# A change to a kernel

A Trainium2 kernel in Tile for eight cores. Each change is traced through the code before it is run; then its result is given, and at the end why.

## The inputs

From the reference program:

~~~python
kernel_name = 'mk_adaln_d1_jaxref_r8_604416'
~~~

The reference program's inputs, by name, type and shape, before any split over the cores:

~~~text
L0_attn_x: bfloat16 [32, 256, 128]
L0_attn_w_qkv: bfloat16 [384, 128]
L0_attn_b_qkv: bfloat16 [384]
L0_attn_w1_write: bfloat16 [64, 128]
L0_attn_w2_write: bfloat16 [64, 128]
L0_attn_w1_read: bfloat16 [64, 128]
L0_attn_w2_read: bfloat16 [64, 128]
L0_attn_w_out: bfloat16 [128, 128]
L0_attn_b_out: bfloat16 [128]
L0_attn_decay_logits: bfloat16 [16]
L0_attn_bias_scale: bfloat16 [16]
L0_ffn_Wg: bfloat16 [128, 8]
L0_ffn_W1: bfloat16 [8, 128, 256]
L0_ffn_W2: bfloat16 [8, 128, 256]
L0_ffn_W3: bfloat16 [8, 256, 128]
L0_c: bfloat16 [32, 128]
L0_wmod: bfloat16 [128, 768]
~~~

## The kernel

This version passes the check below.

~~~python
from concourse import mybir
import concourse.bass as bass
A = mybir.AluOpType
AF = mybir.ActivationFunctionType
AX = mybir.AxisListType
F = mybir.dt.float32
BF = mybir.dt.bfloat16
HF = mybir.dt.float16
SH = ("core_a", "core_b", "hbm")
def input_shard_spec():
    return {"L0_attn_x": (SH, None, None), "L0_c": (SH, None)}
def bcast(ap, axis, n):
    ap = ap.unsqueeze(axis)
    shape = list(ap.shape)
    shape[axis] = n
    return ap.to_broadcast(shape)
def kernel(tc, ins, outs):
    nc = tc.nc
    V, S, G, T = nc.vector, nc.scalar, nc.gpsimd, nc.tensor
    NB = 4
    x_d = ins["L0_attn_x"]
    out_v = outs[0].rearrange("(r b) (p n) d -> b p r (n d)", r=8, n=2)
    from contextlib import ExitStack
    with ExitStack() as es:
        cp = es.enter_context(tc.sbuf_pool(name="const", bufs=1))
        wk = es.enter_context(tc.sbuf_pool(name="work", bufs=2))
        big = es.enter_context(tc.sbuf_pool(name="big", bufs=3))
        dr = es.enter_context(tc.tile_pool(name="dram", bufs=1, space=bass.MemoryType.DRAM))
        x = cp.tile([128, NB, 2, 128], BF, name="x")
        def load_x(eng, b0, b1):
            eng.dma_start(out=x[:, b0:b1].rearrange("p b n d -> p b (n d)"), in_=x_d[b0:b1].rearrange("b (p n) d -> p b (n d)", n=2))
        c_sb = cp.tile([4, 128], BF, name="c_sb")
        wmod = cp.tile([128, 768], BF, name="wmod")
        wT = cp.tile([128, 6, 128], BF, name="wT")
        load_x(nc.sync, 0, 1)
        S.dma_start(out=c_sb[:], in_=ins["L0_c"][:, :])
        S.dma_start(out=wmod[:], in_=ins["L0_wmod"][:, :])
        nc.sync.dma_start_transpose(wT[:, 0:3, :].rearrange("p s o -> p (s o)").unsqueeze(1), ins["L0_attn_w_qkv"][:, :])
        for i, nm in enumerate(["w1_read", "w2_read", "w1_write", "w2_write"]):
            nc.sync.dma_start_transpose(wT[:, 3 + i // 2, 64 * (i % 2):64 * (i % 2) + 64].unsqueeze(1), ins["L0_attn_" + nm][:, :])
        S.preload_act_table_set("natural_log_exp_and_others")
        load_x(nc.sync, 1, 4)
        dl = cp.tile([128, 2, 16], BF, name="dl")
        nc.sync.dma_start(out=dl[:, 0, :], in_=ins["L0_attn_decay_logits"][:].partition_broadcast(128))
        nc.sync.dma_start(out=dl[:, 1, :], in_=ins["L0_attn_bias_scale"][:].partition_broadcast(128))
        bq = cp.tile([128, 384], BF, name="bq")
        G.memset(bq[:], 0.0)
        nc.sync.dma_start(out=bq[0:1, :], in_=ins["L0_attn_b_qkv"][:].unsqueeze(0))
        nc.sync.dma_start_transpose(wT[:, 5:6, :], ins["L0_attn_w_out"][:, :])
        bout = cp.tile([1, 128], BF, name="bout")
        nc.sync.dma_start(out=bout[:], in_=ins["L0_attn_b_out"][:].unsqueeze(0))
        wg = cp.tile([128, 8], BF, name="wg")
        nc.sync.dma_start(out=wg[:], in_=ins["L0_ffn_Wg"][:, :])
        w1 = cp.tile([128, 8, 256], BF, name="w1")
        w2 = cp.tile([128, 8, 256], BF, name="w2")
        w3 = cp.tile([128, 8, 2, 128], BF, name="w3")
        nc.sync.dma_start(out=w1[:], in_=ins["L0_ffn_W1"].rearrange("e d h -> d e h"))
        nc.sync.dma_start(out=w2[:], in_=ins["L0_ffn_W2"].rearrange("e d h -> d e h"))
        nc.sync.dma_start(out=w3[:].rearrange("p e k d -> p (e k) d"), in_=ins["L0_ffn_W3"].rearrange("e (k p) d -> p (e k) d", p=128))
        ident = cp.tile([128, 128], BF, name="ident")
        G.memset(ident[:], 1.0)
        G.affine_select(ident[:], ident[:], pattern=[[1, 128]], compare_op=A.is_equal, fill=0.0, base=0, channel_multiplier=-1)
        identh = cp.tile([128, 128], HF, name="identh")
        epst = cp.tile([128, 1], F, name="epst")
        V.memset(epst[:], 1e-5)
        row0 = cp.tile([128, 128], HF, name="row0")
        V.memset(row0[:], 0.0)
        V.memset(row0[0:1, :], 1.0)
        pos = cp.tile([128, 2], F, name="pos")
        G.iota(pos[:], pattern=[[128, 2]], base=-128, channel_multiplier=1, allow_small_or_imprecise_dtypes=True)
        qtok = [cp.tile([128, 2, 2112], BF, name=f"qtok{i}") for i in range(2)]
        ktok = [cp.tile([128, 2, 8, 128], BF, name=f"ktok{i}") for i in range(2)]
        K2 = [cp.tile([128, 8, 128], BF, name=f"K2_{i}") for i in range(2)]
        vtok = [cp.tile([128, 2, 16, 9], HF, name=f"vtok{b}") for b in range(NB)]
        hT = [cp.tile([128, 257], HF, name=f"hT{b}") for b in range(NB)]
        msk = cp.tile([128, 2, 64], BF, name="msk")
        G.memset(msk[:], 0.0)
        G.memset(msk[:, 1, 0:31], 1.0)
        G.affine_select(msk[:, 0, 0:31], msk[:, 0, 0:31], pattern=[[-4, 31]], compare_op=A.is_ge, fill=-1e36, base=-4, channel_multiplier=1)
        G.affine_select(msk[:, 1, 0:31], msk[:, 1, 0:31], pattern=[[-4, 31]], compare_op=A.is_ge, fill=0.0, base=-4, channel_multiplier=1)
        for j in range(4):
            G.affine_select(msk[:, 0, 31:63], msk[:, 0, 31:63], pattern=[[-4, 32]], compare_op=A.not_equal, fill=2.0 ** (-34 * (j - 2)), base=-j, channel_multiplier=1)
            G.affine_select(msk[:, 1, 31:63], msk[:, 1, 31:63], pattern=[[-4, 32]], compare_op=A.not_equal, fill=-2.0 ** (17 + 34 * (j - 2)), base=-j, channel_multiplier=1)
        def fill_tok(i):
            E = V if i == 0 else G
            E.memset(qtok[i][:].rearrange("p k x -> p (k x)").bitcast(F), 0.0)
            E.memset(ktok[i][:].rearrange("p k i x -> p (k i x)").bitcast(F), 0.0)
            for kb in range(2):
                V.tensor_copy(qtok[i][:, kb, 0:2048].rearrange("p (h x) -> p h x", x=128)[:, :, 64:128], bcast(msk[:, 0], 1, 16))
                V.tensor_copy(ktok[i][:, kb, :, 64:128], bcast(msk[:, 1], 1, 8))
        fill_tok(0)
        for i in range(2):
            V.memset(K2[i][64:128].rearrange("p i x -> p (i x)").bitcast(F), 0.0)
        for b in range(NB):
            G.memset(vtok[b][:, :, :, 8:9], 1.0)
            V.memset(hT[b][:, 0:1], 0.0)
        fill_tok(1)
        sel4 = cp.tile([4, 4, 128], F, name="sel4")
        G.memset(sel4[:], 1.0)
        G.affine_select(sel4[:], sel4[:], pattern=[[1, 4], [0, 128]], compare_op=A.is_equal, fill=0.0, base=0, channel_multiplier=-1)
        tieb = cp.tile([128, 8], F, name="tieb")
        G.iota(tieb[:], pattern=[[1, 8]], base=0, channel_multiplier=0, allow_small_or_imprecise_dtypes=True)
        gbo = cp.tile([128, NB, 128], HF, name="gbo")
        G.memset(gbo[:], 0.0)
        x1 = [cp.tile([128, 2, 128], F, name=f"x1_{b}") for b in range(NB)]
        h2T = [cp.tile([128, 256], HF, name=f"h2T{b}") for b in range(NB)]
        hw = [cp.tile([128, 8, 256], BF, name=f"hw{b}") for b in range(NB)]
        ys = [cp.tile([128, 256], BF, name=f"ys{b}") for b in range(NB)]
        ev = [cp.tile([128, 8, 256], BF, name=f"ev{b}") for b in range(NB)]
        gab = cp.tile([128, NB, 2, 128], F, name="gab")
        wo = cp.tile([128, NB, 128], HF, name="wo")
        mod = cp.tile([128, 6, 4], F, name="mod")
        wqkvT = cp.tile([128, 384], BF, name="wqkvT")
        wl = cp.tile([128, 2, 2, 6, 16], BF, name="wl")
        fac = cp.tile([128, 2, 2, 16], F, name="fac")
        wmf = cp.tile([128, 768], F, name="wmf")
        scT = cp.tile([128, 4], F, name="scT")
        with tc.psum_pool(name="psA", bufs=1) as ps:
            def mt(shape, dt, name, tag="p"):
                return ps.tile(shape, dt, name=name, tag=tag, bufs={"p": 2, "z": 1}[tag])
            def stats(src, mv, n):
                st = wk.tile([128, n, 6], F, name="st", bufs=3)
                for i in range(n):
                    V.bn_stats(st[:, i, :], src[:, i, :])
                    V.bn_aggr(mv[:, i, :], st[:, i, :])
            def rstd(mv, rs, nm):
                S.activation(rs, mv[:, :, 1], AF.Ln, bias=epst[:])
                S.activation(rs, rs, AF.Exp, scale=-0.5)
                V.scalar_tensor_tensor(nm, mv[:, :, 0], -1.0, rs, op0=A.mult, op1=A.mult)
            xn = [cp.tile([128, 2, 128], HF, name=f"xn{b}") for b in range(NB)]
            mv1 = cp.tile([128, NB, 2, 2], F, name="mv1")
            rs1 = cp.tile([128, NB, 2], F, name="rs1")
            nm1 = cp.tile([128, NB, 2], F, name="nm1")
            def norm1(b0, b1):
                for b in range(b0, b1):
                    stats(x[:, b], mv1[:, b], 2)
                rstd(mv1[:, b0:b1].rearrange("p b n s -> p (b n) s"), rs1[:, b0:b1].rearrange("p b n -> p (b n)"), nm1[:, b0:b1].rearrange("p b n -> p (b n)"))
                for b in range(b0, b1):
                    for n in range(2):
                        (V if b == 0 else G).tensor_scalar(xn[b][:, n, :], x[:, b, n, :], rs1[:, b, n:n + 1], nm1[:, b, n:n + 1], op0=A.mult, op1=A.add)
            norm1(0, 1)
            ctp = mt([128, 4], BF, "ctp")
            T.transpose(ctp[:], c_sb[:], ident[0:4, 0:4])
            ce = cp.tile([128, 4], F, name="ce")
            S.activation(ce[:], ctp[:], AF.Exp, scale=-1.0)
            V.tensor_scalar_add(ce[:], ce[:], 1.0)
            V.reciprocal(ce[:], ce[:])
            V.tensor_tensor(scT[:], ctp[:], ce[:], op=A.mult)
            S.copy(wmf[:, 0:256], wmod[:, 0:256])
            mp = mt([128, 6, 4], F, "mp", "z")
            for j in (0, 1):
                T.matmul(mp[:, j, :], lhsT=wmf[:, j * 128:(j + 1) * 128], rhs=scT[:], start=True, stop=True)
            V.tensor_copy(mod[:, 0, :], mp[:, 0, :])
            V.tensor_scalar_add(mod[:, 1, :], mp[:, 1, :], 1.0)
            V.tensor_scalar_mul(wqkvT[:, 0:128], wT[:, 0, :], 8 ** -0.5)
            V.tensor_copy(wqkvT[:, 128:384], wT[:, 1:3, :].rearrange("p a b -> p (a b)"))
            for rw in range(2):
                src = wT[:, 3 + rw, :].rearrange("p (w h c) -> p w c h", w=2, c=4)
                for w in range(2):
                    V.tensor_copy(wl[:, rw, w, 0:4, :], src[:, w])
                    V.tensor_copy(wl[:, rw, w, 4:6, :], src[:, w, 1:3, :])
            V.tensor_scalar_mul(bq[0:1, 0:128], bq[0:1, 0:128], 8 ** -0.5)
            lnd = cp.tile([128, 16], F, name="lnd")
            S.activation(lnd[:], dl[:, 0, :], AF.Exp, scale=-1.0)
            S.activation(lnd[:], lnd[:], AF.Ln, bias=1.0)
            arg = cp.tile([128, 2, 2, 16], F, name="arg")
            for kb in range(2):
                V.tensor_scalar(arg[:, kb, 0, :], lnd[:], pos[:, kb:kb + 1], -1.0, op0=A.mult, op1=A.mult)
                V.tensor_scalar(arg[:, kb, 1, :], lnd[:], pos[:, kb:kb + 1], None, op0=A.mult)
            S.activation(fac[:], arg[:], AF.Exp)
            V.tensor_tensor(fac[:, :, 0, :], fac[:, :, 0, :], bcast(dl[:, 1, :], 1, 2), op=A.mult)
            def late_setup():
                V.tensor_copy(identh[:], ident[:])
                V.tensor_scalar_mul(tieb[:], tieb[:], -1e-6)
                S.copy(wmf[:, 256:768], wmod[:, 256:768])
                yield
                for j in (3, 4):
                    T.matmul(mp[:, j, :], lhsT=wmf[:, j * 128:(j + 1) * 128], rhs=scT[:], start=True, stop=True)
                V.tensor_copy(mod[:, 3, :], mp[:, 3, :])
                V.tensor_scalar_add(mod[:, 4, :], mp[:, 4, :], 1.0)
                yield
                gp = mt([4, 2, 128], F, "gp", "z")
                for i, j in enumerate((2, 5)):
                    T.matmul(gp[:, i, :], lhsT=scT[:], rhs=wmf[:, j * 128:(j + 1) * 128], start=True, stop=True)
                gm = cp.tile([4, 2, 128], F, name="gm")
                gs = cp.tile([4, 2, 128], F, name="gs")
                gv = cp.tile([4, 2, 128], F, name="gv")
                V.tensor_scalar(gs[:], gp[:], 0.0, 2.0, op0=A.is_ge, op1=A.mult)
                V.tensor_copy(gv[:], gp[:])
                V.scalar_tensor_tensor(gm[:], gv[:], -1.0, gv[:], op0=A.mult, op1=A.max)
                V.tensor_scalar_max(gm[:], gm[:], 0.25)
                V.scalar_tensor_tensor(gm[:], gs[:], -1.0, gm[:], op0=A.add, op1=A.mult)
                yield
                for h in range(2):
                    gbp = mt([128, 2, 2, 128], F, "gbp", "z")
                    for b in range(2):
                        T.matmul(gbp[:, b].rearrange("p a d -> p (a d)"), lhsT=sel4[:, 2 * h + b, :], rhs=gm[:].rearrange("p a d -> p (a d)"), start=True, stop=True)
                    S.copy(gab[:, 2 * h:2 * h + 2], gbp[:])
                    yield
                G.tensor_tensor(gbo[0:1], gab[0:1, :, 0, :], bcast(bout[:], 1, NB), op=A.mult)
                G.tensor_tensor(wo[:], gab[:, :, 0, :], bcast(wT[:, 5, :], 1, NB), op=A.mult)
                yield
            res = {}
            def q_(v, o):
                return v[..., o:o + 8]
            def phase_p(b):
                E = V if b == 0 else G
                xp = mt([128, 256], F, "xp")
                xpv = xp[:].rearrange("p (q n) -> p n q", n=2)
                for n in range(2):
                    T.matmul(xpv[:, n, :], lhsT=xn[b][:, n, :], rhs=ident[:], start=True, stop=True)
                V.tensor_scalar(hT[b][:, 1:257], xp[:], mod[:, 1, b:b + 1], mod[:, 0, b:b + 1], op0=A.mult, op1=A.add)
                yield
                q, k, v = qtok[b % 2], ktok[b % 2], vtok[b]
                P = wk.tile([128, 2, 6, 2, 2, 16], BF, name="P")
                qkv = wk.tile([128, 2, 384], F, name="qkv")
                for kb in range(2):
                    cur = hT[b][:, 1 + 128 * kb:129 + 128 * kb]
                    prv = hT[b][:, 128 * kb:128 + 128 * kb]
                    pb = mt([128, 2, 6, 2, 16], F, "pb")
                    pbv = pb[:].rearrange("p w c r h -> p (w c) r h")
                    T.matmul(pbv[:, :, 0, :], lhsT=cur, rhs=wl[:, 0].rearrange("p w c h -> p (w c h)"), start=True, stop=True)
                    T.matmul(pbv[:, 6:12, 1, :], lhsT=cur, rhs=wl[:, 1, 1].rearrange("p c h -> p (c h)"), start=True, stop=True)
                    T.matmul(pbv[:, 0:6, 1, :], lhsT=prv, rhs=wl[:, 1, 0].rearrange("p c h -> p (c h)"), start=True, stop=True)
                    S.copy(P[:].rearrange("p w c k r h -> p (w c) k (r h)")[:, :, kb, :], pbv.rearrange("p w r h -> p w (r h)"))
                    pa = mt([128, 384], F, "pa")
                    T.matmul(pa[:], lhsT=cur, rhs=wqkvT[:], start=True, stop=False)
                    T.matmul(pa[:], lhsT=row0[:], rhs=bq[:], start=False, stop=True)
                    V.tensor_copy(qkv[:, kb, :], pa[:]) if kb == 0 else S.copy(qkv[:, kb, :], pa[:])
                    yield
                qf = qkv[:, :, 0:128].rearrange("p k (h e) -> p k h e", e=8)
                kf = qkv[:, :, 128:256].rearrange("p k (h e) -> p k h e", e=8)
                p1 = P[:, 0].rearrange("p c k r h -> p c (k r h)")
                p2 = P[:, 1].rearrange("p c k r h -> p c (k r h)")
                L = wk.tile([128, 6, 64], BF, name="L")
                Y = wk.tile([128, 6, 64], BF, name="Y")
                V.tensor_tensor(L[:, 0:3], bcast(p1[:, 0], 1, 3), p2[:, 1:4], op=A.mult)
                V.tensor_tensor(L[:, 3:6], p1[:, 2:5], p2[:, 3:6], op=A.mult)
                G.tensor_tensor(Y[:, 0:3], p1[:, 1:4], bcast(p2[:, 0], 1, 3), op=A.mult)
                E.tensor_tensor(Y[:, 3:6], p1[:, 3:6], p2[:, 2:5], op=A.mult)
                V.tensor_tensor(L[:], L[:], Y[:], op=A.subtract)
                E.tensor_tensor(Y[:], L[:], L[:], op=A.mult)
                qv = q[:].rearrange("p k (w y) -> p k w y", w=2)[:, :, :, 0:1024].rearrange("p k w (i x) -> p k w i x", x=128)
                kv = k[:, :, :, 0:64].rearrange("p k i (w x) -> p k w i x", w=2)
                q5 = qkv[:, :, 0:128].rearrange("p k (w i e) -> p k w i e", w=2, e=8)
                k5 = qkv[:, :, 128:256].rearrange("p k (w i e) -> p k w i e", w=2, e=8)
                for kb in range(2):
                    for r in range(2):
                        G.tensor_copy(q_(qv[:, kb], 8 * r), q5[:, kb])
                        G.tensor_copy(q_(kv[:, kb], 16 * r), k5[:, kb])
                    E.tensor_tensor(q_(qv[:, kb], 16), q5[:, kb], q_(qv[:, kb], 0), op=A.subtract)
                    E.tensor_tensor(q_(kv[:, kb], 8), k5[:, kb], q_(kv[:, kb], 0), op=A.subtract)
                ss = wk.tile([128, 64], F, name="ss")
                V.tensor_reduce(ss[:], Y[:].rearrange("p c m -> p m c"), axis=AX.X, op=A.add)
                V.tensor_scalar_max(ss[:], ss[:], 1e-24)
                S.activation(ss[:], ss[:], AF.Ln)
                S.activation(ss[:], ss[:], AF.Exp, scale=-0.5)
                g = wk.tile([128, 2, 2, 16], F, name="g")
                V.tensor_tensor(g[:].rearrange("p k r h -> p (k r h)"), ss[:], fac[:].rearrange("p k r h -> p (k r h)"), op=A.mult)
                Lv = L[:].rearrange("p c (k r w i) -> p k r w i c", k=2, r=2, w=2)
                gv_ = g[:].rearrange("p k r (w i) -> p k r w i", w=2)
                for kb in range(2):
                    V.tensor_tensor(qv[:, kb, :, :, 24:30], Lv[:, kb, 0], bcast(gv_[:, kb, 0], 3, 6), op=A.mult)
                    V.tensor_tensor(kv[:, kb, :, :, 24:27], Lv[:, kb, 1, :, :, 3:6], bcast(gv_[:, kb, 1], 3, 3), op=A.mult)
                    V.tensor_tensor(kv[:, kb, :, :, 27:30], Lv[:, kb, 1, :, :, 0:3], bcast(gv_[:, kb, 1], 3, 3), op=A.mult)
                qk = wk.tile([128, 2, 16, 8], F, name="qk")
                V.tensor_tensor(qk[:], qf, kf, op=A.mult)
                V.tensor_copy(v[:, :, :, 0:8], qkv[:, :, 256:384].rearrange("p k (h e) -> p k h e", e=8))
                pd = wk.tile([128, 32], F, name="pd")
                V.tensor_reduce(pd[:], qk[:].rearrange("p k h e -> p (k h) e"), axis=AX.X, op=A.add)
                S.activation(pd[:], pd[:], AF.Exp)
                vd = wk.tile([128, 32, 9], BF, name="vd")
                G.tensor_tensor(vd[:], v[:].rearrange("p k h e -> p (k h) e"), bcast(pd[:], 2, 9), op=A.mult)
                Q = wk.tile([128, 2, 16, 128], BF, name="Q")
                K = wk.tile([128, 2, 8, 128], BF, name="K")
                res[b] = (Q, K, vd)
                nc.sync.dma_start_transpose(K[:, 0], k[:, 0].rearrange("p i x -> p (i x)"))
                nc.sync.dma_start_transpose(Q[:, 0, 0:8], q[:, 0, 0:1024])
                nc.sync.dma_start_transpose(Q[:, 0, 8:16], q[:, 0, 1024:2048])
                nc.scalar.dma_start(out=K2[b % 2][0:64], in_=K[0:64, 0])
                nc.sync.dma_start_transpose(Q[:, 1], q[:, 1, 0:2048])
                nc.sync.dma_start_transpose(K[:, 1], k[:, 1].rearrange("p i x -> p (i x)"))
                yield
            def phase_a(b):
                Q, K, vd = res[b]
                op = ps.tile([128, 2, 16, 9], F, name="op", tag="op", bufs=1)
                res[b] = op
                v = vtok[b]
                pend = []
                def pv(pt, ty, h0):
                    kb, qb = ((0, 0), (0, 1), (1, 1))[ty]
                    for m in range(8):
                        h = h0 + m
                        T.matmul(op[:, qb, h, :], lhsT=pt[:, m, :], rhs=v[:, kb, h, :], start=False, stop=ty == 2 and h == 15, skip_group_check=True)
                for ty in range(3):
                    kb, qb = ((0, 0), (0, 1), (1, 1))[ty]
                    ks = K2[b % 2] if ty == 1 else K[:, kb]
                    for h0 in (0, 8):
                        u = ps.tile([128, 8, 128], F, name="su", tag="su", bufs=2)
                        for m in range(8):
                            T.matmul(u[:, m, :], lhsT=ks[:, m, :], rhs=Q[:, qb, h0 + m, :], start=m % 4 == 0, stop=m % 4 == 3, skip_group_check=True)
                        pt = big.tile([128, 8, 128], BF, name="pt", bufs=4)
                        S.activation(pt[:].rearrange("p m q -> p (m q)"), u[:].rearrange("p m q -> p (m q)"), AF.Exp)
                        pend.append((pt, ty, h0))
                        if ty == 0 and h0 == 0:
                            T.matmul(op[:].rearrange("p k h e -> p (k h e)"), lhsT=ident[:], rhs=vd[:].rearrange("p m e -> p (m e)"), start=True, stop=False, skip_group_check=True)
                        while len(pend) > 1:
                            pv(*pend.pop(0))
                        yield
                pv(*pend.pop(0))
            def phase_z(b):
                op = res[b]
                om = op[:].rearrange("p k h e -> p (k h) e")
                rc = wk.tile([128, 32], F, name="rc")
                V.reciprocal(rc[:], om[:, :, 8])
                o = wk.tile([128, 2, 128], HF, name="o")
                V.tensor_tensor(o[:].rearrange("p k (h e) -> p (k h) e", e=8), om[:, :, 0:8], bcast(rc[:], 2, 8), op=A.mult)
                yield
                to = mt([128, 2, 128], HF, "to", "z")
                for kb in range(2):
                    T.transpose(to[:, kb, :], o[:, kb, :], identh[:])
                oT = wk.tile([128, 256], HF, name="oT")
                V.tensor_copy(oT[:], to[:].rearrange("p k t -> p (k t)"))
                yield
                wp = mt([128, 2, 128], F, "wp", "z")
                for n in range(2):
                    T.matmul(wp[:, n, :], lhsT=row0[:], rhs=gbo[:, b, :], start=True, stop=False)
                    T.matmul(wp[:, n, :], lhsT=oT[:].rearrange("p (q n) -> p n q", n=2)[:, n, :], rhs=wo[:, b, :], start=False, stop=True)
                V.tensor_tensor(x1[b][:], wp[:], x[:, b], op=A.add)
                mv = wk.tile([128, 2, 2], F, name="mv")
                rs = wk.tile([128, 2], F, name="rs")
                nm = wk.tile([128, 2], F, name="nm")
                stats(x1[b], mv, 2)
                rstd(mv, rs[:], nm[:])
                xn2 = wk.tile([128, 2, 128], HF, name="xn2")
                for n in range(2):
                    (V if b == NB - 1 else G).tensor_scalar(xn2[:, n, :], x1[b][:, n, :], rs[:, n:n + 1], nm[:, n:n + 1], op0=A.mult, op1=A.add)
                yield
                th = mt([128, 2, 128], HF, "th", "z")
                for n in range(2):
                    T.transpose(th[:, n, :], xn2[:, n, :], identh[:])
                V.tensor_scalar(h2T[b][:], th[:].rearrange("p n t -> p (n t)"), mod[:, 4, b:b + 1], mod[:, 3, b:b + 1], op0=A.mult, op1=A.add)
                yield
                lp = mt([128, 2, 8], F, "lp", "z")
                for n in range(2):
                    T.matmul(lp[:, n, :], lhsT=h2T[b][:, 128 * n:128 * n + 128], rhs=wg[:], start=True, stop=True)
                lg = wk.tile([128, 2, 8], F, name="lg")
                V.tensor_tensor(lg[:], lp[:], bcast(tieb[:], 1, 2), op=A.add)
                mx = wk.tile([128, 2, 8], F, name="mx")
                for n in range(2):
                    V.max(mx[:, n, :], lg[:, n, :])
                keep = wk.tile([128, 2, 8], F, name="keep")
                ex = wk.tile([128, 2, 8], F, name="ex")
                V.tensor_tensor(keep[:], lg[:], mx[:, :, 1:2].to_broadcast([128, 2, 8]), op=A.is_ge)
                V.tensor_tensor(ex[:], lg[:], mx[:, :, 0:1].to_broadcast([128, 2, 8]), op=A.subtract)
                S.activation(ex[:], ex[:], AF.Exp)
                V.tensor_tensor(ex[:], ex[:], keep[:], op=A.mult)
                sm = wk.tile([128, 2], F, name="sm")
                V.tensor_reduce(sm[:], ex[:], axis=AX.X, op=A.add)
                V.reciprocal(sm[:], sm[:])
                cw = wk.tile([128, 2, 8], BF, name="cw")
                V.tensor_tensor(cw[:], ex[:], bcast(sm[:], 2, 8), op=A.mult)
                yield
                tcw = mt([8, 2, 128], BF, "tcw", "z")
                for n in range(2):
                    T.transpose(tcw[:, n, :], cw[:, n, :], ident[:])
                cwT = wk.tile([8, 256], BF, name="cwT")
                V.tensor_copy(cwT[:], tcw[:].rearrange("p n t -> p (n t)"))
                cd = dr.tile([8, 256], BF, name=f"cd{b}")
                nc.sync.dma_start(out=cd[:], in_=cwT[:])
                wb = big.tile([128, 8, 256], BF, name="wb", bufs=2)
                nc.sync.dma_start(out=wb[:].rearrange("p e t -> p (e t)"), in_=cd[:].rearrange("e t -> (e t)").partition_broadcast(128))
                E = G if b < NB - 1 else V
                E.tensor_tensor(hw[b][:, 0:4], wb[:, 0:4], bcast(h2T[b][:], 1, 4), op=A.mult)
                V.tensor_tensor(hw[b][:, 4:8], wb[:, 4:8], bcast(h2T[b][:], 1, 4), op=A.mult)
                yield
            from itertools import chain
            def drive(main, bg, per):
                for _ in main:
                    for _ in range(per):
                        if next(bg, 0) is None:
                            continue
                for _ in bg:
                    pass
            norm1(1, 4)
            drive(phase_p(0), phase_p(1), 1)
            drive(phase_a(0), chain(late_setup(), phase_p(2)), 2)
            drive(phase_a(1), chain(phase_z(0), phase_p(3)), 2)
            drive(phase_a(2), phase_z(1), 1)
            drive(phase_a(3), phase_z(2), 1)
            for _ in phase_z(3):
                pass
        with tc.psum_pool(name="psM", bufs=1, reuse_waits="tile") as ps, \
                tc.collective(replica_groups=[list(range(8))], shared_outs=[e[:] for e in ev], sems=NB) as cc:
            for b in range(NB):
                yp = ps.tile([128, 2, 128], F, name="yp", tag="yp", bufs=2)
                for e in range(8):
                    u = ps.tile([128, 2, 256], F, name="u", tag="u", bufs=3)
                    v = ps.tile([128, 2, 256], F, name="v", tag="v", bufs=3)
                    for m in range(2):
                        T.matmul(u[:, m, :], lhsT=w1[:, e, 128 * m:128 * m + 128], rhs=h2T[b][:], start=True, stop=True)
                    for m in range(2):
                        T.matmul(v[:, m, :], lhsT=w2[:, e, 128 * m:128 * m + 128], rhs=hw[b][:, e, :], start=True, stop=True)
                    su = wk.tile([128, 2, 256], BF, name="silu", bufs=3)
                    S.activation(su[:], u[:], AF.Silu)
                    hh = wk.tile([128, 2, 256], BF, name="hh", bufs=3)
                    V.tensor_tensor(hh[:], su[:], v[:], op=A.mult)
                    for n in range(2):
                        for m in range(2):
                            T.matmul(yp[:, n, :], lhsT=hh[:, m, 128 * n:128 * n + 128], rhs=w3[:, e, m, :], start=(e == 0 and n == 0 and m == 0), stop=(e == 7 and m == 1), skip_group_check=True)
                yt = wk.tile([128, 2, 128], F, name="yt")
                V.tensor_tensor(yt[:], yp[:], bcast(gab[:, b, 1, :], 1, 2), op=A.mult)
                V.tensor_tensor(ys[b][:].rearrange("p (n d) -> p n d", n=2), yt[:], x1[b][:], op=A.add)
                cc.remote_dma_broadcast_einops(ev[b][:], ys[b][:], remote_sem=cc.sems[b], repeat="R p f -> S p R f")
            for b in range(NB):
                cc.wait_inc(cc.sems[b], 16, acquire=[ev[b][:]])
                nc.sync.dma_start(out=out_v[b], in_=ev[b][:])
~~~

## The check

Each version is built for the chip and then run in the instruction-level simulator with its race detector on. The run must end, and the outputs must be finite and agree with the reference within bounds. A version can fail by a data race, a semaphore race, a deadlock, NaN or inf, wrong values, a read of memory that it has not written, or a refusal by the build. The simulator fills memory that was never written with NaN and refuses most reads of bytes that still belong to an earlier tile. Tile gives a tile its slot at its first write; tiles of one tag take their slots in the order in which the code first writes them, while other ready work may be reordered; a deadlock over slots is found when the kernel is built. The race detector takes semaphore waits and drains, with what follows from them, as order. Queue order serves between TensorE's matmuls and transposes, except in the row-tile case below; on another engine it does not order a compute instruction's write after an earlier compute instruction's read, whatever the distance. It also counts as data races, when nothing orders them, two engines on one PSUM bank and 32-partition quadrant, reads included; two matmuls from different row tiles of one tiling mode into one bank and quadrant; and two Pool instructions in which different Q7 cores both read or both write the same 16 partitions, the cores being counted from each operand's start partition. A wait on an engine's compute instruction covers its earlier compute instructions. Most reads of SBUF or PSUM bytes last written under another tensor's name are refused, padding included.

## Change 1, to the kernel above

~~~diff
--- before.py
+++ after.py
@@ -31,77 +31,33 @@
             eng.dma_start(out=x[:, b0:b1].rearrange("p b n d -> p b (n d)"), in_=x_d[b0:b1].rearrange("b (p n) d -> p b (n d)", n=2))
         c_sb = cp.tile([4, 128], BF, name="c_sb")
         wmod = cp.tile([128, 768], BF, name="wmod")
-        wT = cp.tile([128, 6, 128], BF, name="wT")
+        wraw = cp.tile([128, 5, 128], BF, name="wraw")
         load_x(nc.sync, 0, 1)
         S.dma_start(out=c_sb[:], in_=ins["L0_c"][:, :])
+        nc.sync.dma_start(out=wraw[:, 0:3, :], in_=ins["L0_attn_w_qkv"].rearrange("(s p) d -> p s d", p=128))
         S.dma_start(out=wmod[:], in_=ins["L0_wmod"][:, :])
-        nc.sync.dma_start_transpose(wT[:, 0:3, :].rearrange("p s o -> p (s o)").unsqueeze(1), ins["L0_attn_w_qkv"][:, :])
         for i, nm in enumerate(["w1_read", "w2_read", "w1_write", "w2_write"]):
-            nc.sync.dma_start_transpose(wT[:, 3 + i // 2, 64 * (i % 2):64 * (i % 2) + 64].unsqueeze(1), ins["L0_attn_" + nm][:, :])
+            (nc.sync if i % 2 else S).dma_start(out=wraw[64 * (i % 2):64 * (i % 2) + 64, 3 + i // 2, :], in_=ins["L0_attn_" + nm][:, :])
         S.preload_act_table_set("natural_log_exp_and_others")
         load_x(nc.sync, 1, 4)
+        bq = cp.tile([128, 384], BF, name="bq")
+        V.memset(bq[:], 0.0)
+        nc.sync.dma_start(out=bq[0:1, :], in_=ins["L0_attn_b_qkv"][:].unsqueeze(0))
         dl = cp.tile([128, 2, 16], BF, name="dl")
         nc.sync.dma_start(out=dl[:, 0, :], in_=ins["L0_attn_decay_logits"][:].partition_broadcast(128))
         nc.sync.dma_start(out=dl[:, 1, :], in_=ins["L0_attn_bias_scale"][:].partition_broadcast(128))
-        bq = cp.tile([128, 384], BF, name="bq")
-        G.memset(bq[:], 0.0)
-        nc.sync.dma_start(out=bq[0:1, :], in_=ins["L0_attn_b_qkv"][:].unsqueeze(0))
-        nc.sync.dma_start_transpose(wT[:, 5:6, :], ins["L0_attn_w_out"][:, :])
-        bout = cp.tile([1, 128], BF, name="bout")
-        nc.sync.dma_start(out=bout[:], in_=ins["L0_attn_b_out"][:].unsqueeze(0))
-        wg = cp.tile([128, 8], BF, name="wg")
-        nc.sync.dma_start(out=wg[:], in_=ins["L0_ffn_Wg"][:, :])
-        w1 = cp.tile([128, 8, 256], BF, name="w1")
-        w2 = cp.tile([128, 8, 256], BF, name="w2")
-        w3 = cp.tile([128, 8, 2, 128], BF, name="w3")
-        nc.sync.dma_start(out=w1[:], in_=ins["L0_ffn_W1"].rearrange("e d h -> d e h"))
-        nc.sync.dma_start(out=w2[:], in_=ins["L0_ffn_W2"].rearrange("e d h -> d e h"))
-        nc.sync.dma_start(out=w3[:].rearrange("p e k d -> p (e k) d"), in_=ins["L0_ffn_W3"].rearrange("e (k p) d -> p (e k) d", p=128))
         ident = cp.tile([128, 128], BF, name="ident")
         G.memset(ident[:], 1.0)
         G.affine_select(ident[:], ident[:], pattern=[[1, 128]], compare_op=A.is_equal, fill=0.0, base=0, channel_multiplier=-1)
-        identh = cp.tile([128, 128], HF, name="identh")
         epst = cp.tile([128, 1], F, name="epst")
         V.memset(epst[:], 1e-5)
         row0 = cp.tile([128, 128], HF, name="row0")
         V.memset(row0[:], 0.0)
         V.memset(row0[0:1, :], 1.0)
-        pos = cp.tile([128, 2], F, name="pos")
-        G.iota(pos[:], pattern=[[128, 2]], base=-128, channel_multiplier=1, allow_small_or_imprecise_dtypes=True)
-        qtok = [cp.tile([128, 2, 2112], BF, name=f"qtok{i}") for i in range(2)]
-        ktok = [cp.tile([128, 2, 8, 128], BF, name=f"ktok{i}") for i in range(2)]
-        K2 = [cp.tile([128, 8, 128], BF, name=f"K2_{i}") for i in range(2)]
-        vtok = [cp.tile([128, 2, 16, 9], HF, name=f"vtok{b}") for b in range(NB)]
         hT = [cp.tile([128, 257], HF, name=f"hT{b}") for b in range(NB)]
-        msk = cp.tile([128, 2, 64], BF, name="msk")
-        G.memset(msk[:], 0.0)
-        G.memset(msk[:, 1, 0:31], 1.0)
-        G.affine_select(msk[:, 0, 0:31], msk[:, 0, 0:31], pattern=[[-4, 31]], compare_op=A.is_ge, fill=-1e36, base=-4, channel_multiplier=1)
-        G.affine_select(msk[:, 1, 0:31], msk[:, 1, 0:31], pattern=[[-4, 31]], compare_op=A.is_ge, fill=0.0, base=-4, channel_multiplier=1)
-        for j in range(4):
-            G.affine_select(msk[:, 0, 31:63], msk[:, 0, 31:63], pattern=[[-4, 32]], compare_op=A.not_equal, fill=2.0 ** (-34 * (j - 2)), base=-j, channel_multiplier=1)
-            G.affine_select(msk[:, 1, 31:63], msk[:, 1, 31:63], pattern=[[-4, 32]], compare_op=A.not_equal, fill=-2.0 ** (17 + 34 * (j - 2)), base=-j, channel_multiplier=1)
-        def fill_tok(i):
-            E = V if i == 0 else G
-            E.memset(qtok[i][:].rearrange("p k x -> p (k x)").bitcast(F), 0.0)
-            E.memset(ktok[i][:].rearrange("p k i x -> p (k i x)").bitcast(F), 0.0)
-            for kb in range(2):
-                V.tensor_copy(qtok[i][:, kb, 0:2048].rearrange("p (h x) -> p h x", x=128)[:, :, 64:128], bcast(msk[:, 0], 1, 16))
-                V.tensor_copy(ktok[i][:, kb, :, 64:128], bcast(msk[:, 1], 1, 8))
-        fill_tok(0)
-        for i in range(2):
-            V.memset(K2[i][64:128].rearrange("p i x -> p (i x)").bitcast(F), 0.0)
         for b in range(NB):
-            G.memset(vtok[b][:, :, :, 8:9], 1.0)
             V.memset(hT[b][:, 0:1], 0.0)
-        fill_tok(1)
-        sel4 = cp.tile([4, 4, 128], F, name="sel4")
-        G.memset(sel4[:], 1.0)
-        G.affine_select(sel4[:], sel4[:], pattern=[[1, 4], [0, 128]], compare_op=A.is_equal, fill=0.0, base=0, channel_multiplier=-1)
-        tieb = cp.tile([128, 8], F, name="tieb")
-        G.iota(tieb[:], pattern=[[1, 8]], base=0, channel_multiplier=0, allow_small_or_imprecise_dtypes=True)
-        gbo = cp.tile([128, NB, 128], HF, name="gbo")
-        G.memset(gbo[:], 0.0)
+        identh = cp.tile([128, 128], HF, name="identh")
         x1 = [cp.tile([128, 2, 128], F, name=f"x1_{b}") for b in range(NB)]
         h2T = [cp.tile([128, 256], HF, name=f"h2T{b}") for b in range(NB)]
         hw = [cp.tile([128, 8, 256], BF, name=f"hw{b}") for b in range(NB)]
@@ -109,12 +65,14 @@
         ev = [cp.tile([128, 8, 256], BF, name=f"ev{b}") for b in range(NB)]
         gab = cp.tile([128, NB, 2, 128], F, name="gab")
         wo = cp.tile([128, NB, 128], HF, name="wo")
+        woT = cp.tile([128, 128], BF, name="woT")
         mod = cp.tile([128, 6, 4], F, name="mod")
         wqkvT = cp.tile([128, 384], BF, name="wqkvT")
         wl = cp.tile([128, 2, 2, 6, 16], BF, name="wl")
         fac = cp.tile([128, 2, 2, 16], F, name="fac")
-        wmf = cp.tile([128, 768], F, name="wmf")
+        wmf = cp.tile([128, 2, 128], F, name="wmf")
         scT = cp.tile([128, 4], F, name="scT")
+        scb = cp.tile([128, 4], BF, name="scb")
         with tc.psum_pool(name="psA", bufs=1) as ps:
             def mt(shape, dt, name, tag="p"):
                 return ps.tile(shape, dt, name=name, tag=tag, bufs={"p": 2, "z": 1}[tag])
@@ -122,11 +80,8 @@
                 st = wk.tile([128, n, 6], F, name="st", bufs=3)
                 for i in range(n):
                     V.bn_stats(st[:, i, :], src[:, i, :])
+                for i in range(n):
                     V.bn_aggr(mv[:, i, :], st[:, i, :])
-            def rstd(mv, rs, nm):
-                S.activation(rs, mv[:, :, 1], AF.Ln, bias=epst[:])
-                S.activation(rs, rs, AF.Exp, scale=-0.5)
-                V.scalar_tensor_tensor(nm, mv[:, :, 0], -1.0, rs, op0=A.mult, op1=A.mult)
             xn = [cp.tile([128, 2, 128], HF, name=f"xn{b}") for b in range(NB)]
             mv1 = cp.tile([128, NB, 2, 2], F, name="mv1")
             rs1 = cp.tile([128, NB, 2], F, name="rs1")
@@ -134,7 +89,11 @@
             def norm1(b0, b1):
                 for b in range(b0, b1):
                     stats(x[:, b], mv1[:, b], 2)
-                rstd(mv1[:, b0:b1].rearrange("p b n s -> p (b n) s"), rs1[:, b0:b1].rearrange("p b n -> p (b n)"), nm1[:, b0:b1].rearrange("p b n -> p (b n)"))
+                rs, nm = rs1[:, b0:b1].rearrange("p b n -> p (b n)"), nm1[:, b0:b1].rearrange("p b n -> p (b n)")
+                mv = mv1[:, b0:b1].rearrange("p b n s -> p (b n) s")
+                S.activation(rs, mv[:, :, 1], AF.Ln, bias=epst[:])
+                S.activation(rs, rs, AF.Exp, scale=-0.5)
+                V.scalar_tensor_tensor(nm, mv[:, :, 0], -1.0, rs, op0=A.mult, op1=A.mult)
                 for b in range(b0, b1):
                     for n in range(2):
                         (V if b == 0 else G).tensor_scalar(xn[b][:, n, :], x[:, b, n, :], rs1[:, b, n:n + 1], nm1[:, b, n:n + 1], op0=A.mult, op1=A.add)
@@ -145,21 +104,64 @@
             S.activation(ce[:], ctp[:], AF.Exp, scale=-1.0)
             V.tensor_scalar_add(ce[:], ce[:], 1.0)
             V.reciprocal(ce[:], ce[:])
+            V.tensor_tensor(scb[:], ctp[:], ce[:], op=A.mult)
             V.tensor_tensor(scT[:], ctp[:], ce[:], op=A.mult)
-            S.copy(wmf[:, 0:256], wmod[:, 0:256])
             mp = mt([128, 6, 4], F, "mp", "z")
-            for j in (0, 1):
-                T.matmul(mp[:, j, :], lhsT=wmf[:, j * 128:(j + 1) * 128], rhs=scT[:], start=True, stop=True)
-            V.tensor_copy(mod[:, 0, :], mp[:, 0, :])
-            V.tensor_scalar_add(mod[:, 1, :], mp[:, 1, :], 1.0)
-            V.tensor_scalar_mul(wqkvT[:, 0:128], wT[:, 0, :], 8 ** -0.5)
-            V.tensor_copy(wqkvT[:, 128:384], wT[:, 1:3, :].rearrange("p a b -> p (a b)"))
+            for j in (0, 1, 3, 4):
+                T.matmul(mp[:, j, :], lhsT=wmod[:, j * 128:(j + 1) * 128], rhs=scb[:], start=True, stop=True)
+            mpv = mp[:].rearrange("p (a j) b -> p a j b", a=2)
+            mov = mod[:].rearrange("p (a j) b -> p a j b", a=2)
+            V.tensor_copy(mov[:, :, 0, :], mpv[:, :, 0, :])
+            V.tensor_scalar_add(mov[:, :, 1, :], mpv[:, :, 1, :], 1.0)
+            tl = mt([128, 2, 128], BF, "tl")
+            for i in range(2):
+                T.transpose(tl[:, i, :], wraw[:, 3 + i, :], ident[:])
+            tp = mt([128, 3, 128], BF, "tp")
+            for i in range(3):
+                T.transpose(tp[:, i, :], wraw[:, i, :], ident[:])
             for rw in range(2):
-                src = wT[:, 3 + rw, :].rearrange("p (w h c) -> p w c h", w=2, c=4)
+                src = tl[:, rw, :].rearrange("p (w h c) -> p w c h", w=2, c=4)
                 for w in range(2):
-                    V.tensor_copy(wl[:, rw, w, 0:4, :], src[:, w])
-                    V.tensor_copy(wl[:, rw, w, 4:6, :], src[:, w, 1:3, :])
+                    (S.copy if rw else V.tensor_copy)(wl[:, rw, w, 0:4, :], src[:, w])
+                    (S.copy if rw else V.tensor_copy)(wl[:, rw, w, 4:6, :], src[:, w, 1:3, :])
+            S.mul(wqkvT[:, 0:128], tp[:, 0, :], 8 ** -0.5)
+            S.copy(wqkvT[:, 128:384], tp[:, 1:3, :].rearrange("p a b -> p (a b)"))
             V.tensor_scalar_mul(bq[0:1, 0:128], bq[0:1, 0:128], 8 ** -0.5)
+            qtok = [cp.tile([128, 2, 2112], BF, name=f"qtok{i}") for i in range(2)]
+            ktok = [cp.tile([128, 2, 8, 128], BF, name=f"ktok{i}") for i in range(2)]
+            K2 = [cp.tile([128, 8, 128], BF, name=f"K2_{i}") for i in range(2)]
+            vtok = [cp.tile([128, 2, 16, 9], HF, name=f"vtok{b}") for b in range(NB)]
+            msk = cp.tile([128, 2, 64], BF, name="msk")
+            pos = cp.tile([128, 2], F, name="pos")
+            G.iota(pos[:], pattern=[[128, 2]], base=-128, channel_multiplier=1, allow_small_or_imprecise_dtypes=True)
+            G.memset(msk[:], 0.0)
+            G.memset(msk[:, 1, 0:31], 1.0)
+            G.affine_select(msk[:, 0, 0:31], msk[:, 0, 0:31], pattern=[[-4, 31]], compare_op=A.is_ge, fill=-1e36, base=-4, channel_multiplier=1)
+            G.affine_select(msk[:, 1, 0:31], msk[:, 1, 0:31], pattern=[[-4, 31]], compare_op=A.is_ge, fill=0.0, base=-4, channel_multiplier=1)
+            for j in range(4):
+                G.affine_select(msk[:, 0, 31:63], msk[:, 0, 31:63], pattern=[[-4, 32]], compare_op=A.not_equal, fill=2.0 ** (-34 * (j - 2)), base=-j, channel_multiplier=1)
+                G.affine_select(msk[:, 1, 31:63], msk[:, 1, 31:63], pattern=[[-4, 32]], compare_op=A.not_equal, fill=-2.0 ** (17 + 34 * (j - 2)), base=-j, channel_multiplier=1)
+            def fill_tok(i):
+                for kb in range(2):
+                    qh = qtok[i][:, kb, 0:2048].rearrange("p (h x) -> p h x", x=128)
+                    G.memset(qh[:, :, 0:64].bitcast(F), 0.0)
+                    G.memset(ktok[i][:, kb, :, 0:64].bitcast(F), 0.0)
+                    V.tensor_copy(qh[:, :, 64:128], bcast(msk[:, 0], 1, 16))
+                    V.tensor_copy(ktok[i][:, kb, :, 64:128], bcast(msk[:, 1], 1, 8))
+            fill_tok(0)
+            for b in range(NB):
+                G.memset(vtok[b][:, :, :, 8:9], 1.0)
+            for i in range(2):
+                G.memset(K2[i][64:128].rearrange("p i x -> p (i x)").bitcast(F), 0.0)
+            bout = cp.tile([1, 128], BF, name="bout")
+            wg = cp.tile([128, 8], BF, name="wg")
+            w1 = cp.tile([128, 8, 256], BF, name="w1")
+            w2 = cp.tile([128, 8, 256], BF, name="w2")
+            w3 = cp.tile([128, 8, 2, 128], BF, name="w3")
+            gbo = cp.tile([128, NB, 128], HF, name="gbo")
+            tieb = cp.tile([128, 8], F, name="tieb")
+            mhalf = cp.tile([128, 2], F, name="mhalf")
+            euler = cp.tile([128, 2], F, name="euler")
             lnd = cp.tile([128, 16], F, name="lnd")
             S.activation(lnd[:], dl[:, 0, :], AF.Exp, scale=-1.0)
             S.activation(lnd[:], lnd[:], AF.Ln, bias=1.0)
@@ -170,18 +172,21 @@
             S.activation(fac[:], arg[:], AF.Exp)
             V.tensor_tensor(fac[:, :, 0, :], fac[:, :, 0, :], bcast(dl[:, 1, :], 1, 2), op=A.mult)
             def late_setup():
+                fill_tok(1)
+                nc.sync.dma_start_transpose(woT[:].unsqueeze(1), ins["L0_attn_w_out"][:, :])
+                nc.sync.dma_start(out=bout[:], in_=ins["L0_attn_b_out"][:].unsqueeze(0))
+                nc.sync.dma_start(out=wg[:], in_=ins["L0_ffn_Wg"][:, :])
                 V.tensor_copy(identh[:], ident[:])
-                V.tensor_scalar_mul(tieb[:], tieb[:], -1e-6)
-                S.copy(wmf[:, 256:768], wmod[:, 256:768])
-                yield
-                for j in (3, 4):
-                    T.matmul(mp[:, j, :], lhsT=wmf[:, j * 128:(j + 1) * 128], rhs=scT[:], start=True, stop=True)
-                V.tensor_copy(mod[:, 3, :], mp[:, 3, :])
-                V.tensor_scalar_add(mod[:, 4, :], mp[:, 4, :], 1.0)
+                G.memset(mhalf[:], -0.5)
+                G.memset(euler[:], 2.718281828459045)
+                G.iota(tieb[:], pattern=[[1, 8]], base=0, channel_multiplier=0, allow_small_or_imprecise_dtypes=True)
+                G.tensor_scalar(tieb[:], tieb[:], -1e-6, 0.0, op0=A.mult, op1=A.add)
+                G.memset(gbo[:].bitcast(F), 0.0)
+                S.copy(wmf[:], wmod[:].rearrange("p (a j d) -> p a j d", a=2, j=3)[:, :, 2])
                 yield
                 gp = mt([4, 2, 128], F, "gp", "z")
-                for i, j in enumerate((2, 5)):
-                    T.matmul(gp[:, i, :], lhsT=scT[:], rhs=wmf[:, j * 128:(j + 1) * 128], start=True, stop=True)
+                for i in range(2):
+                    T.matmul(gp[:, i, :], lhsT=scT[:], rhs=wmf[:, i], start=True, stop=True)
                 gm = cp.tile([4, 2, 128], F, name="gm")
                 gs = cp.tile([4, 2, 128], F, name="gs")
                 gv = cp.tile([4, 2, 128], F, name="gv")
@@ -190,15 +195,15 @@
                 V.scalar_tensor_tensor(gm[:], gv[:], -1.0, gv[:], op0=A.mult, op1=A.max)
                 V.tensor_scalar_max(gm[:], gm[:], 0.25)
                 V.scalar_tensor_tensor(gm[:], gs[:], -1.0, gm[:], op0=A.add, op1=A.mult)
-                yield
-                for h in range(2):
-                    gbp = mt([128, 2, 2, 128], F, "gbp", "z")
-                    for b in range(2):
-                        T.matmul(gbp[:, b].rearrange("p a d -> p (a d)"), lhsT=sel4[:, 2 * h + b, :], rhs=gm[:].rearrange("p a d -> p (a d)"), start=True, stop=True)
-                    S.copy(gab[:, 2 * h:2 * h + 2], gbp[:])
-                    yield
+                gd = dr.tile([4, 256], F, name="gd")
+                nc.sync.dma_start(out=gd[:], in_=gm[:].rearrange("b a d -> b (a d)"))
+                nc.sync.dma_start(out=gab[:].rearrange("p b a d -> p (b a d)"), in_=gd[:].rearrange("b x -> (b x)").partition_broadcast(128))
+                yield
                 G.tensor_tensor(gbo[0:1], gab[0:1, :, 0, :], bcast(bout[:], 1, NB), op=A.mult)
-                G.tensor_tensor(wo[:], gab[:, :, 0, :], bcast(wT[:, 5, :], 1, NB), op=A.mult)
+                G.tensor_tensor(wo[:], gab[:, :, 0, :], bcast(woT[:], 1, NB), op=A.mult)
+                nc.sync.dma_start(out=w1[:], in_=ins["L0_ffn_W1"].rearrange("e d h -> d e h"))
+                nc.sync.dma_start(out=w2[:], in_=ins["L0_ffn_W2"].rearrange("e d h -> d e h"))
+                nc.sync.dma_start(out=w3[:].rearrange("p e k d -> p (e k) d"), in_=ins["L0_ffn_W3"].rearrange("e (k p) d -> p (e k) d", p=128))
                 yield
             res = {}
             def q_(v, o):
@@ -331,10 +336,12 @@
                 rs = wk.tile([128, 2], F, name="rs")
                 nm = wk.tile([128, 2], F, name="nm")
                 stats(x1[b], mv, 2)
-                rstd(mv, rs[:], nm[:])
+                G.tensor_scalar(rs[:], mv[:, :, 1], 1.0, 1e-5, op0=A.mult, op1=A.add)
+                G.tensor_tensor(rs[:], rs[:], mhalf[:], op=A.pow)
+                V.scalar_tensor_tensor(nm[:], mv[:, :, 0], -1.0, rs[:], op0=A.mult, op1=A.mult)
                 xn2 = wk.tile([128, 2, 128], HF, name="xn2")
                 for n in range(2):
-                    (V if b == NB - 1 else G).tensor_scalar(xn2[:, n, :], x1[b][:, n, :], rs[:, n:n + 1], nm[:, n:n + 1], op0=A.mult, op1=A.add)
+                    V.tensor_scalar(xn2[:, n, :], x1[b][:, n, :], rs[:, n:n + 1], nm[:, n:n + 1], op0=A.mult, op1=A.add)
                 yield
                 th = mt([128, 2, 128], HF, "th", "z")
                 for n in range(2):
@@ -349,17 +356,22 @@
                 mx = wk.tile([128, 2, 8], F, name="mx")
                 for n in range(2):
                     V.max(mx[:, n, :], lg[:, n, :])
-                keep = wk.tile([128, 2, 8], F, name="keep")
-                ex = wk.tile([128, 2, 8], F, name="ex")
-                V.tensor_tensor(keep[:], lg[:], mx[:, :, 1:2].to_broadcast([128, 2, 8]), op=A.is_ge)
-                V.tensor_tensor(ex[:], lg[:], mx[:, :, 0:1].to_broadcast([128, 2, 8]), op=A.subtract)
-                S.activation(ex[:], ex[:], AF.Exp)
-                V.tensor_tensor(ex[:], ex[:], keep[:], op=A.mult)
-                sm = wk.tile([128, 2], F, name="sm")
-                V.tensor_reduce(sm[:], ex[:], axis=AX.X, op=A.add)
-                V.reciprocal(sm[:], sm[:])
+                ed = wk.tile([128, 2], F, name="ed")
+                V.tensor_tensor(ed[:], mx[:, :, 1], mx[:, :, 0], op=A.subtract)
+                G.tensor_tensor(ed[:], euler[:], ed[:], op=A.pow)
+                k1 = wk.tile([128, 2, 8], F, name="k1")
+                k2 = wk.tile([128, 2, 8], F, name="k2")
+                V.tensor_tensor(k2[:], lg[:], mx[:, :, 1:2].to_broadcast([128, 2, 8]), op=A.is_ge)
+                V.tensor_tensor(k1[:], lg[:], mx[:, :, 0:1].to_broadcast([128, 2, 8]), op=A.is_ge)
+                wt = wk.tile([128, 3, 2], F, name="wt")
+                V.tensor_scalar_add(wt[:, 0], ed[:], 1.0)
+                V.reciprocal(wt[:, 0], wt[:, 0])
+                V.tensor_tensor(wt[:, 1], ed[:], wt[:, 0], op=A.mult)
+                V.tensor_tensor(wt[:, 2], wt[:, 0], wt[:, 1], op=A.subtract)
                 cw = wk.tile([128, 2, 8], BF, name="cw")
-                V.tensor_tensor(cw[:], ex[:], bcast(sm[:], 2, 8), op=A.mult)
+                V.tensor_tensor(k2[:], k2[:], bcast(wt[:, 1], 2, 8), op=A.mult)
+                V.tensor_tensor(k1[:], k1[:], bcast(wt[:, 2], 2, 8), op=A.mult)
+                V.tensor_tensor(cw[:], k1[:], k2[:], op=A.add)
                 yield
                 tcw = mt([8, 2, 128], BF, "tcw", "z")
                 for n in range(2):
@@ -382,36 +394,43 @@
                             continue
                 for _ in bg:
                     pass
+            def phase_m(b):
+                yp = mt([128, 2, 128], F, "yp")
+                prev = None
+                def wy(e, hh):
+                    for m in range(2):
+                        for n in range(2):
+                            T.matmul(yp[:, n, :], lhsT=hh[:, m, 128 * n:128 * n + 128], rhs=w3[:, e, m, :], start=(e == 0 and n == 0 and m == 0), stop=(e == 7 and m == 1), skip_group_check=True)
+                for e in range(8):
+                    u = ps.tile([128, 2, 2, 256], F, name="uv", tag="su", bufs=2)
+                    su = wk.tile([128, 2, 256], BF, name="silu", bufs=3)
+                    hh = wk.tile([128, 2, 256], BF, name="hh", bufs=3)
+                    for m in range(2):
+                        T.matmul(u[:, m, 0, :], lhsT=w1[:, e, 128 * m:128 * m + 128], rhs=h2T[b][:], start=True, stop=True)
+                        T.matmul(u[:, m, 1, :], lhsT=w2[:, e, 128 * m:128 * m + 128], rhs=hw[b][:, e, :], start=True, stop=True)
+                        S.activation(su[:, m], u[:, m, 0, :], AF.Silu)
+                        V.tensor_tensor(hh[:, m], su[:, m], u[:, m, 1, :], op=A.mult)
+                    if prev:
+                        wy(*prev)
+                    prev = (e, hh)
+                    yield
+                wy(*prev)
+                yt = wk.tile([128, 2, 128], F, name="yt")
+                V.tensor_tensor(yt[:], yp[:], bcast(gab[:, b, 1, :], 1, 2), op=A.mult)
+                V.tensor_tensor(ys[b][:].rearrange("p (n d) -> p n d", n=2), yt[:], x1[b][:], op=A.add)
+            drive(phase_p(0), iter(()), 1)
             norm1(1, 4)
-            drive(phase_p(0), phase_p(1), 1)
-            drive(phase_a(0), chain(late_setup(), phase_p(2)), 2)
+            drive(phase_a(0), chain(phase_p(1), late_setup(), phase_p(2)), 3)
             drive(phase_a(1), chain(phase_z(0), phase_p(3)), 2)
             drive(phase_a(2), phase_z(1), 1)
             drive(phase_a(3), phase_z(2), 1)
-            for _ in phase_z(3):
-                pass
-        with tc.psum_pool(name="psM", bufs=1, reuse_waits="tile") as ps, \
-                tc.collective(replica_groups=[list(range(8))], shared_outs=[e[:] for e in ev], sems=NB) as cc:
-            for b in range(NB):
-                yp = ps.tile([128, 2, 128], F, name="yp", tag="yp", bufs=2)
-                for e in range(8):
-                    u = ps.tile([128, 2, 256], F, name="u", tag="u", bufs=3)
-                    v = ps.tile([128, 2, 256], F, name="v", tag="v", bufs=3)
-                    for m in range(2):
-                        T.matmul(u[:, m, :], lhsT=w1[:, e, 128 * m:128 * m + 128], rhs=h2T[b][:], start=True, stop=True)
-                    for m in range(2):
-                        T.matmul(v[:, m, :], lhsT=w2[:, e, 128 * m:128 * m + 128], rhs=hw[b][:, e, :], start=True, stop=True)
-                    su = wk.tile([128, 2, 256], BF, name="silu", bufs=3)
-                    S.activation(su[:], u[:], AF.Silu)
-                    hh = wk.tile([128, 2, 256], BF, name="hh", bufs=3)
-                    V.tensor_tensor(hh[:], su[:], v[:], op=A.mult)
-                    for n in range(2):
-                        for m in range(2):
-                            T.matmul(yp[:, n, :], lhsT=hh[:, m, 128 * n:128 * n + 128], rhs=w3[:, e, m, :], start=(e == 0 and n == 0 and m == 0), stop=(e == 7 and m == 1), skip_group_check=True)
-                yt = wk.tile([128, 2, 128], F, name="yt")
-                V.tensor_tensor(yt[:], yp[:], bcast(gab[:, b, 1, :], 1, 2), op=A.mult)
-                V.tensor_tensor(ys[b][:].rearrange("p (n d) -> p n d", n=2), yt[:], x1[b][:], op=A.add)
-                cc.remote_dma_broadcast_einops(ev[b][:], ys[b][:], remote_sem=cc.sems[b], repeat="R p f -> S p R f")
-            for b in range(NB):
-                cc.wait_inc(cc.sems[b], 16, acquire=[ev[b][:]])
-                nc.sync.dma_start(out=out_v[b], in_=ev[b][:])
+            drive(phase_z(3), phase_m(0), 1)
+            with tc.collective(replica_groups=[list(range(8))], shared_outs=[e[:] for e in ev], sems=NB) as cc:
+                for b in range(NB):
+                    if b:
+                        for _ in phase_m(b):
+                            pass
+                    cc.remote_dma_broadcast_einops(ev[b][:], ys[b][:], remote_sem=cc.sems[b], repeat="R p f -> S p R f")
+                for b in range(NB):
+                    cc.wait_inc(cc.sems[b], 16, acquire=[ev[b][:]])
+                    nc.sync.dma_start(out=out_v[b], in_=ev[b][:])
~~~

### Trace

1. Hunks in order.
   - Setup: `wT` becomes `wraw` [128,5,128] with plain DMAs. `bq` is cleared on Vector. `qtok`, `ktok`, `K2`, `vtok`, `msk` and `pos` move later, and `sel4` goes.
   - `fill_tok` clears only columns 0:64 of each head. `fill_tok(1)` leaves the setup.
   - New `woT`, `scb` and a smaller `wmf`. `rstd` is folded into `norm1`.
   - Modulation: four bf16 matmuls into `mp` (tag "z").
   - Weights: PE transposes into `tl` and `tp` (tag "p"), evacuated by Vector and Scalar.
   - `late_setup`: now opens with `fill_tok(1)`, loads `woT`, `bout`, `wg`, sends `gm` through DRAM `gd` to `gab`, and loads `w1`, `w2`, `w3`.
   - `phase_z`: Pool `pow` replaces Ln/Exp, and a two-weight form replaces the softmax.
   - `phase_m`: the expert loop moves into psA, with tags "p" and "su".
   - Driver: `phase_p(0)` alone, then `chain(phase_p(1), late_setup(), phase_p(2))` behind `phase_a(0)`. The collective now nests in psA.

2. `wraw`: rows 0:128 of slots 0..2 come from `rearrange("(s p) d -> p s d", p=128)`. Slots 3 and 4 get 64 rows from the read or write w1 and 64 from w2. For i=0..3 the targets are (0:64,3), (64:128,3), (0:64,4), (64:128,4), so every byte is written. The transpose of slot 3 puts w1 in columns 0:64 and w2 in 64:128, the old `wT` layout, and `p (w h c)` splits it as before. No gap here.

3. PSUM space: "p" 2 banks, "z" 1, "op" 1 (2·16·9·4 = 1152 B), "su" 2 × 4096 B = 4 banks, together 8. `uv` is 2·2·256·4 = 4096 B, the same size as `su`. `tl` is 512 B and `tp` 768 B. The slots fit.

4. Does the order of tag "p" block? First writes go ctp, tl, tp. `tp` takes the slot of `ctp`, whose readers are the Exp and the two multiplies, all earlier in the code and dependent on nothing later. In "z", `mp` is fully read before `gp`. There is no cycle.

5. `mp` columns j=2 and 5 are never written. The copies read `mpv[:, :, 0]` and `mpv[:, :, 1]`, which are j = 0, 3 and 1, 4. All of these come from matmuls with `start=True`. Each start clears bits and no data, as the Trainium skill's PSUM page states, so earlier columns survive.

6. `tl` is read by Vector for rw=0 and by Scalar for rw=1, in one bank and all quadrants. Would that collide? Tile orders any same-bank pair of two engines within a tensor, so the bank is shared in turn.

7. `fill_tok` itself. Per head the new code writes 0:64 by `G.memset(qh[:, :, 0:64].bitcast(F), 0.0)` and 64:128 by the mask copies. The tail 2048:2112 stays unwritten. `qv` splits 2112 into 2 × 1056 and takes 0:1024 of each half, so w=1 head i starts at 1056+128i, and the last written column is 1056+896+30 = 1982. The transposes read up to 2048. For i=0 the tail is never read, and `fill_tok(0)` is issued before `phase_p(0)`. The first buffer is sound.

8. Who writes the second buffer before its first read? `fill_tok(1)` has one call, the first line of `late_setup()`. The driver runs `chain(phase_p(1), late_setup(), phase_p(2))`, and a chain exhausts its first generator before it enters the second.
   - `phase_p` yields after `hT`, after kb=0, after kb=1 and at its end: four yields.
   - With `per` = 3, the first trip of `phase_a(0)` takes three of them. The second trip takes the fourth, then resumes past it, ends `phase_p(1)`, and only then starts `late_setup`.
   - So the entire body of `phase_p(1)` is traced before any instruction of `fill_tok(1)`.

9. What does `phase_p(1)` write in `qtok[1]`? `b % 2` = 1, so `q` is `qtok[1]`. For w=0 heads the writes are columns 0:8, 8:16, 16:24 and 24:30; for w=1 heads they are 32:62 of the 128-wide block. `k` gets 0:30 and 32:62 of each block. Nothing writes q columns 30:128 of a w=0 head, q columns 0:32 or 62:128 of a w=1 head, or k columns 30:32 and 62:128.
   The reads follow in the same body: `nc.sync.dma_start_transpose(K[:, 0], k[:, 0].rearrange("p i x -> p (i x)"))` takes all 1024 columns of `ktok[1][:, 0]`, and `q[:, 0, 0:1024]` and `q[:, 0, 1024:2048]` take the q ones. They cover bytes no instruction has written.

10. Could reordering rescue it? Tile records the later memset and mask copies as writes after those reads, so `fill_tok(1)` has to wait for the transposes. `qtok[1]` and `ktok[1]` come from `cp` with `bufs=1` and their own names, so no earlier tile supplies the bytes. The bytes hold the simulator's NaN fill, on every schedule. They would then go through K and Q into the scores of batch 1. `phase_p(3)` would find the masks in place; batch 1 does not.

11. Remaining places, briefly.
   - `gm` to `gd` to `gab` is ordered by Tile on the DRAM tile.
   - `euler` and `mhalf` are filled before `phase_z`. Whether Pool takes `pow` in this builder the Trainium skill does not say.
   - `yp` in `phase_m`: the sole start is e=0, n=0, m=0; n=1 then finds clear bits and overwrites. Swapping the m and n loops is harmless.
   - `u[:, m]` is exactly one bank; the Vector read of `u[:, m, 1]` follows Scalar through `su`.
   - `K2[64:128]` is cleared on Pool and 0:64 is loaded by DMA; the halves are disjoint.

12. Weighing: the slots, banks and accumulation close. The fault at steps 8 to 10 is certain: the transposes of `phase_p(1)` read unfilled columns of `ktok[1]` and `qtok[1]`. The reading of unwritten memory comes first, and NaN in the scores of batch 1 is its consequence. The forecast is a failure as a read of never-written memory, with a NaN report as the nearest alternative.

Verdict before the run: it reads memory that it has not written, or goes out of bounds (chance of passing: 3 in 100).

### Result

The version read memory that it had not written, or went out of bounds.

~~~text
concourse.bass_interp.WorkerFailure: Worker process crashed during simulation: 1 (exit code 1), 2 (exit code 1), 3 (exit code 1), 4 (exit code 1), 5 (exit code 1), 6 (exit code 1), 7 (exit code 1), 8 (exit code 1)
Worker 1 raised RuntimeError: Attempt to read data for sbuf tensor qtok1_226 (id: 60) accessed memory that's partially uninitialized
(The other workers' errors are in this exception's `raised`, and on stderr.)
~~~

## Trying a fix

Steps 8 to 10 already found it: `qtok1_226` is the second q buffer, `qtok[1]`, which `phase_p(1)` transposes before `fill_tok(1)` in `late_setup()` is traced. The repair must fill both second buffers first, so the call moves ahead of the drive that runs `phase_p(1)`.

~~~diff
--- before.py
+++ after.py
@@ -173,5 +173,4 @@
             V.tensor_tensor(fac[:, :, 0, :], fac[:, :, 0, :], bcast(dl[:, 1, :], 1, 2), op=A.mult)
             def late_setup():
-                fill_tok(1)
                 nc.sync.dma_start_transpose(woT[:].unsqueeze(1), ins["L0_attn_w_out"][:, :])
                 nc.sync.dma_start(out=bout[:], in_=ins["L0_attn_b_out"][:].unsqueeze(0))
@@ -421,4 +420,5 @@
             drive(phase_p(0), iter(()), 1)
             norm1(1, 4)
+            fill_tok(1)
             drive(phase_a(0), chain(phase_p(1), late_setup(), phase_p(2)), 3)
             drive(phase_a(1), chain(phase_z(0), phase_p(3)), 2)
~~~

`fill_tok(1)` now precedes every access of `qtok[1]` and `ktok[1]`, and its ranges 0:64 and 64:128 cover every column the transposes read. It takes no slot of a shared tag and adds no space. The first fault may have hidden others: Pool's `pow` values, or the Pool memset of `K2[i][64:128]`, whose cores count from partition 64 while other Pool work counts from 0. That memset is the larger doubt. Chance of passing: 72 in 100.

The patched version passed the check.

The run confirms that the moved call closes the unwritten read; the patched version was not run on a chip. It also ends the forecast's doubt about `K2[i][64:128]` and Pool's `pow` as far as this check goes. The patch cures the fault. What it gives up is the change's deferral of `fill_tok(1)` into the work behind `phase_a(0)`, while the rest of `late_setup` stays there. The printed code shows no second place to mend.

## Why change 1 failed

The check refuses most reads of memory that nothing has written, those of these DMA transposes among them, and an access recorded later in program order cannot supply an earlier read. Before the change, `fill_tok(1)` stood in the setup, ahead of every phase, and that place protected the second buffers.

A chip would be harmed too (not run): batch 1's scores would use stale bytes where the causal mask belongs.

The trace in hindsight. The cause was reached. Steps 8 to 10 decided it, and their counts hold.

Step 7 is false in "the last written column is 1982": 1056+896+30 = 1982 is the exclusive end, so the last column that `phase_p` writes there is 1981. The conclusion that the tail is not read stands, since the transposes stop at 2048.

Step 11 left open whether Pool takes `pow` in this builder. The patched version keeps those lines, so the builder and simulator accept them; the chip is not settled. The trace named no second fault, and the run showed none.

To carry over. When an initialisation call is moved into a generator that a driver chains after others, run the chain by hand and confirm that the fill stands in program order before the first read of any byte that only the fill writes, not merely before a later one.
